# A change to a kernel

A Trainium2 kernel in raw Bass. Each change is traced through the code before it is run; then its result is given, and at the end why.

## The inputs

From the reference program:

~~~python
kernel_name = 'mk_gnn_resnorm_d2_gnn_r8_86a6dd'
~~~

The reference program's inputs, by name, type and shape:

~~~text
x: float32 [6250, 48]
src: int32 [200000]
dst: int32 [200000]
edge_attr_40: float32 [200000, 40]
edge_weight: float32 [200000]
node_type_119: int32 [6250]
node_vec: float32 [6250]
L1_gnn_W1: float32 [48, 40]
L1_gnn_b1: float32 [48]
L1_gnn_W2: float32 [48, 48]
L1_gnn_b2: float32 [48]
L1_gnn_emb: float32 [119, 32]
L1_gnn_adaptW: float32 [32, 32]
L1_gnn_gamma: float32 [48]
L1_gnn_beta: float32 [48]
~~~

## The kernel

This version passes the check below. Parts that the changes do not touch are left out, as marked.

~~~python
from contextlib import ExitStack, contextmanager
from math import pi
import concourse.bass as bass
from concourse import mybir
F32 = mybir.dt.float32
BF16 = mybir.dt.bfloat16
F16 = mybir.dt.float16
I32 = mybir.dt.int32
U32 = mybir.dt.uint32
ALU = mybir.AluOpType
ACT = mybir.ActivationFunctionType
AX = mybir.AxisListType.X
P = 128
# ... lines 14 to 16 left out
    def __init__(self, engine, sem, base=0):
        self.engine, self.sem, self.base, self.n = engine, sem, base, 0
# ... lines 19 to 24 left out
def gnn(nc, x, src, dst, edge_attr, edge_weight, node_type, node_vec, W1, b1, W2, b2, emb, adaptW, gamma, beta, out):
    N, H = x.shape
    E, R = edge_attr.shape
    G = emb.shape[1]
# ... lines 29 to 31 left out
    SP_ = 125
    SPW = 112
    assert 0 < SPW < SP_ - 1
    ST = E // SP_
    assert SP_ * ST == E
    WD = H + 1 + G
    with ExitStack() as ctx:
        def sb(name, shape, dt=F32, c=ctx):
            return c.enter_context(nc.sbuf_tensor(name, shape, dt))
# ... lines 41 to 43 left out
        def sem(name):
            while name in seen:
                name += "_"
            seen.add(name)
            return nc.alloc_semaphore(name=name)
# ... lines 49 to 75 left out
        HALO = P - AL
        SH = P // AL
        ER = -(-E // P)
        NT = emb.shape[0]
        ZW = 10 * P
        types_of = lambda g: (g * ZW, min((g + 1) * ZW, N))
        WT = 32
        WE = WT * P
        PW = H + 3
# ... lines 85 to 110 left out
        ident_b = sb("ident_b", [P, P], BF16)
# ... lines 112 to 144 left out
        def types_in(eng, zt, q, s_zt):
            a, b = types_of(q)
            eng.dma_start(zt[:, q % 2, 0:b - a], node_type.rearrange("(o n) -> o n", o=1)[:, a:b].to_broadcast([NT, b - a])).then_inc(s_zt[q % 2], 16)
        def setup(edges_in, first_memsets):
# ... lines 149 to 151 left out
            with nc.Block() as block, ExitStack() as c:
# ... lines 153 to 163 left out
                def _(dve):
# ... lines 165 to 181 left out
                    nc.vector.tensor_copy(ident_b[:, :], ident[:, :])
                    nc.vector.tensor_tensor(above_b[:, :], ones[:, :], below[:, :], ALU.subtract)
                    nc.vector.drain()
                    nc.vector.tensor_tensor(above_b[:, :], above_b[:, :], ident_b[:, :], ALU.subtract)
# ... lines 186 to 235 left out
                        pe.wait_ge(s_eTc, n)
                    for i in range(a, b):
                        x_ = nc.tensor.transpose(pt[:, (i - a) * P:(i - a + 1) * P], emb_n[:, i, :], ident[:, :])
                    x_.then_inc(s_eT, 1)
                    pe.wait_ge(s_eTc, n + 1)
                    if n:
                        pe.wait_ge(s_qc, n)
                    for i in range(a, b):
                        x_ = nc.tensor.matmul(pq[:, (i - a) * G:(i - a + 1) * G], eT[:, (i - a) * P:(i - a + 1) * P], awT[:, :])
                    x_.then_inc(s_q, 1)
            def copies(act):
                for n, (a, b) in enumerate(lots):
                    act.wait_ge(s_eT, n + 1)
                    if n:
                        act.wait_ge(s_q, n)
                    nc.scalar.activation(eT[:, 0:(b - a) * P], pt[:, 0:(b - a) * P], ACT.Copy).then_inc(s_eTc, 1)
                    act.wait_ge(s_q, n + 1)
                    nc.scalar.activation(dst_n[:, a:b, H + 1:WD], pq[:, 0:(b - a) * G].rearrange("p (s g) -> p s g", g=G), ACT.Copy).then_inc(s_qc, 1)
            return copies
        def cutoff(name, block, ew, cw, beside=None, behind=None):
            s_arg, s_sin = sem(name + "_arg"), sem(name + "_sin")
            def vector(dve):
                nc.vector.tensor_scalar(cw[:, :], ew[:, :], CUTOFF, None, ALU.min).then_inc(s_arg, 1)
                dve.wait_ge(s_sin, 1)
                nc.vector.tensor_scalar(ew[:, :], ew[:, :], CUTOFF, None, ALU.is_lt)
                nc.vector.tensor_scalar(cw[:, :], cw[:, :], 1.0, 0.5, ALU.add, ALU.mult)
                nc.vector.drain()
                nc.vector.tensor_tensor(cw[:, :], cw[:, :], ew[:, :], ALU.mult)
            @block.scalar
            def _(act):
                if beside:
                    beside(act)
                act.wait_ge(s_arg, 1)
                nc.scalar.activation(cw[:, :], cw[:, :], ACT.Sin, bias=halfpi[0:SP_, :], scale=-pi / CUTOFF).then_inc(s_sin, 1)
# ... lines 270 to 276 stand in the diff
                HI = QC + QC % 2
                KP = NR // 4
                NG = QC // QG
                PAIRS = -(-NB // 2)
                assert KP * 4 == NR and NT <= P and NG * 5 == PAIRS and QC >= 2 * KP // 2
                key_sb = sb("key_sb", [SP_, ST + HALO], I32, c)
                cw = sb("cw", [SP_, ST], F32, c)
                a_i = sb("a_i", [SP_, 2, NR], I32, c)
                a2 = sb("a2", [SP_, 2, NR, 2], BF16, c)
                io_i = sb("i_ioi", [P, P], I32, c)
                io_w = pair_k[:, :, :].rearrange("p n t -> p (n t)").bitcast(I32)[:, 0:NB * WT].rearrange("p (s j) -> p s j", j=WT)
                near = sb("near", [P, QC, P], I32, c)
                ohlo = near[0:SP_, :, :].rearrange("p n e -> p (n e)").bitcast(BF16)[:, 0:2 * KP * P].rearrange("p (u k l) -> p u k l", u=2, l=P)
                ohhi = pair_b[0:SP_, :, :].rearrange("p n t -> p (n t)")[:, 0:NR * HI].rearrange("p (k h) -> p k h", h=HI)
                above = sb("i_above", [P, P], F32, c)
                cnt = sb("cnt", [P, QC], F32, c)
                upto = sb("i_upto", [P, QC], F32, c)
                bound_i = sb("bound_i", [P, QC], I32, c)
                bound = sb("bound", [P, QC], F32, c)
                at_f = sb("at_f", [P, QC], F32, c)
                at_u = sb("at_u", [P, QC], U32, c)
                at_i = sb("at_i", [P, 3, QC], I32, c)
                type_i = sb("i_typei", [P, 1], I32, c)
                type_f = sb("i_typef", [P, 1], F32, c)
                ohz = sb("i_ohz", [NT, 2, ZW], BF16, c)
                etT = sb("i_etT", [G, NT], F32, c)
                tab = sb("i_tab", [NT, 3, 2, G], BF16, c)
                f_i = sb("f_i", [P, QG, P], I32, c)
                lane = sb("lane", [P, QG, P], BF16, c)
                dl = sb("dl", [P, QG, P], F32, c)
                is_d = sb("is_d", [P, 2, QG, P], BF16, c)
                off = sb("off", [P, QG, P], F32, c)
                combo = sb("combo", [P, QG, P], BF16, c)
                degp = sb("degp", [P, QC, GR], F32, c)
                bad = sb("bad", [P, 3], F32, c)
                pair = ew
                bad_row = win.pK
                pP = ps("pP", [P, 2, 1024], BF16, c)
                pC, pZ, pQ = win.pR, win.pG, win.pT
                s_dst, s_src, s_ew, s_et = s_edges
# ... lines 317 to 328 left out
                with nc.Block() as block:
                    def copies(act):
                        for g in range(NG):
                            cols = slice(g * QG * P, (g + 1) * QG * P)
                            act.wait_ge(s_tr, g + 1)
                            for n, to in enumerate((pair_b, pair_k)):
                                nc.scalar.activation(to[:, cols, :], pP[:, n, 0:QG * P].unsqueeze(2).to_broadcast([P, QG * P, 2]),
# ... lines 336 to 342 left out
                    def zero_first(act):
                        act.wait_ge(s_z, 1)
                        act.wait_ge(s_edge, 16 * (2 * SH + 1))
                        for n in range(DG):
                            act.dma_start(stretch(n), zero[:, :].unsqueeze(1)).then_inc(s_zd, 16)
# ... lines 348 to 351 left out
                    cut = cutoff("icut", block, ew, cw, None, behind)
                    @block.sync
                    def _(sp):
# ... lines 355 to 359 left out
                        sp.dma_start(shifted[:, E:ER * P].unsqueeze(0), key_sb[SP_ - 1:SP_, ST:ST + ER * P - E].unsqueeze(1).to_broadcast([1, SH, ER * P - E])).then_inc(s_edge, 16)
# ... lines 361 to 363 left out
                        for q in range(2, NG):
                            sp.wait_ge(s_ohz, q - 1)
                            types_in(sp, zt, q, s_zt)
                        sp.wait_ge(s_deg, 1)
                        with nc.allow_non_contiguous_dma(reason="a word per node"):
                            sp.dma_start(degT.rearrange("(c l d) -> l c d", l=P, d=GR), degp[:, :, :]).then_inc(s_degT, 16)
                        sp.wait_ge(s_st, 32)
                    @block.gpsimd
                    def _(pool):
                        nc.gpsimd.iota(io_i[:, :], pattern=[[1, P]], base=0, channel_multiplier=0).then_inc(s_io, 1)
                        nc.gpsimd.iota(type_i[:, :], pattern=[[0, 1]], base=0, channel_multiplier=1).then_inc(s_io, 1)
# ... lines 375 to 385 left out
                    def _(pe):
# ... lines 387 to 397 left out
                        nc.tensor.transpose(pQ[0:G, 0:NT], et[:, 0, :], ident[0:NT, 0:NT]).then_inc(s_eT, 1)
                        pe.wait_ge(s_eTc, 1)
                        nc.tensor.matmul(pQ[0:NT, P:P + G], etT[:, :], awT[:, :]).then_inc(s_q, 1)
                        pe.wait_ge(s_tab, 1)
                        for g in range(NG):
                            pe.wait_ge(s_pair, g + 1)
                            if g:
                                pe.wait_ge(s_cp[0], g)
                                pe.wait_ge(s_cp[1], g)
                            for n, what in enumerate((lane, combo)):
                                for j in range(QG):
                                    m = nc.tensor.transpose(pP[:, n, j * P:(j + 1) * P], what[:, j, :], ident_b[:, :])
                            m.then_inc(s_tr, 1)
                            for n in range(5 * g, 5 * g + 5):
                                pe.wait_ge(s_ohz, g + 1)
                                if n >= 2:
                                    pe.wait_ge(s_pzc, n - 1)
                                for b in nodes_of(n):
                                    at = b * P - g * ZW
                                    m = nc.tensor.matmul(pZ[:, n % 2, (b % 2) * 6 * G:(b % 2 + 1) * 6 * G], ohz[:, g % 2, at:at + P],
                                                         tab[:, :, :, :].rearrange("p t e g -> p (t e g)"))
                                m.then_inc(s_pz, 1)
                        pe.wait_ge(s_bad, 1)
                        nc.tensor.matmul(bad_row[0:1, 0:3], ones[:, 0:1], bad[:, :]).then_inc(s_badT, 1)
                    @block.vector
                    def _(dve):
                        dve.wait_ge(s_dst, 48)
                        dve.wait_ge(s_src, 48)
                        nc.vector.scalar_tensor_tensor(key_sb[:, :], dst_sb[:, :], 13, src_sb[:, :], ALU.logical_shift_left,
                                                       ALU.bitwise_or).then_inc(s_key, 1)
                        nc.vector.memset(bad[:, :], 0.0)
                        nc.vector.tensor_tensor(above[:, :], ones[:, :], below[:, :], ALU.subtract)
                        dve.wait_ge(s_io, 3)
# ... lines 431 to 436 stand in the diff
                        nc.vector.tensor_scalar(a_i[:, 1, :], dst_sb[:, 0:ST:AL], 8, None, ALU.logical_shift_right)
                        nc.vector.drain()
                        nc.vector.tensor_copy(a2[:, :, :, :], a_i[:, :, :].unsqueeze(3).to_broadcast([SP_, 2, NR, 2]))
                        nc.vector.drain()
                        twos = lambda n, m: io_k[0:SP_, 0:n].rearrange("p (a t) -> p a t", t=2).unsqueeze(1).to_broadcast([SP_, m, n // 2, 2])
                        nc.vector.tensor_tensor(ohhi[:, :, :].rearrange("p k (a t) -> p k a t", t=2), twos(HI, NR),
                                                a2[:, 1, :, :].unsqueeze(2).to_broadcast([SP_, NR, HI // 2, 2]), ALU.is_equal)
                        for q in range(4):
                            if q >= 2:
                                dve.wait_ge(s_lof, q - 1)
                            nc.vector.tensor_tensor(ohlo[:, q % 2, :, :].rearrange("p k (a t) -> p k a t", t=2), twos(P, KP),
                                                    a2[:, 0, q * KP:(q + 1) * KP, :].unsqueeze(2).to_broadcast([SP_, KP, P // 2, 2]),
                                                    ALU.is_equal).then_inc(s_lo, 1)
                        dve.wait_ge(s_lof, 4)
                        nc.vector.tensor_copy(cnt[:, :], pC[:, 0:QC])
                        nc.vector.drain()
                        nc.vector.tensor_tensor_scan(upto[:, :], ones[:, 0:QC], cnt[:, :], 0.0, ALU.mult, ALU.add)
                        nc.vector.drain()
                        nc.vector.tensor_tensor(upto[:, :], upto[:, :], cnt[:, :], ALU.subtract)
                        nc.vector.drain().then_inc(s_pre, 1)
                        dve.wait_ge(s_sum, 1)
                        nc.vector.tensor_scalar(at_f[:, :], pC[:, 64:64 + QC], -1.0, 0.0, ALU.add, ALU.max)
                        nc.vector.drain()
                        nc.vector.drain()
                        nc.vector.tensor_copy(at_i[:, 0, :], at_f[:, :])
                        nc.vector.drain()
                        nc.vector.tensor_scalar(at_i[:, 1, :], at_i[:, 0, :], SH - 1, None, ALU.bitwise_and)
                        nc.vector.tensor_scalar(at_i[:, 2, :], at_i[:, 0, :], SH.bit_length() - 1, None, ALU.logical_shift_right)
                        nc.vector.drain()
                        nc.vector.scalar_tensor_tensor(at_u[:, :], at_i[:, 1, :], float(ER), at_i[:, 2, :], ALU.mult, ALU.add).then_inc(s_at, 1)
                        nc.vector.memset(zero[:, :], 0.0).then_inc(s_z, 1)
                        dve.wait_ge(s_ew, 32)
                        cut(dve)
# ... lines 470 to 472 left out
                        def types(q):
                            a, b = types_of(q)
                            dve.wait_ge(s_zt[q % 2], 16 * (q // 2) + 16)
# ... lines 476 to 479 left out
                            nc.vector.tensor_scalar(ohz[:, q % 2, 0:b - a], zt[:, q % 2, 0:b - a], type_f[0:NT, :], None, ALU.is_equal)
# ... lines 481 to 483 left out
                        nc.vector.tensor_copy(et[:, 1, :], pQ[0:NT, P:P + G])
                        nc.vector.drain()
                        split(dve, [tab[:, t, :, :] for t in range(3)], et[:, :, :], lambda i: nc.vector.drain())
                        nc.vector.drain().then_inc(s_tab, 1)
                        types(1)
                        nc.vector.tensor_tensor(pair[:, 0:ST - 1], dst_sb[:, 0:ST - 1], dst_sb[:, 1:ST], ALU.is_gt)
                        nc.vector.tensor_tensor(bad[0:SP_ - 1, 1:2], dst_sb[0:SP_ - 1, ST - 1:ST], dst_sb[0:SP_ - 1, ST:ST + 1], ALU.is_gt)
# ... lines 491 to 496 left out
                        for g in range(NG):
# ... lines 498 to 502 left out
                            step(nc.vector.tensor_tensor(dl[:, :, :], f_i[:, :, :], bound[:, cols].unsqueeze(2).to_broadcast([P, QG, P]), ALU.subtract))
# ... lines 504 to 524 left out
        def edge_windows(c):
# ... lines 526 to 535 left out
            hid = sb("w_hid", [2 * H + 1, CT // 2, P], F32, c)
            f_i = sb("w_fi", [P, 5, WT], I32, c)
            d_f = sb("w_df", [P, WT], F32, c)
            base_e = sb("w_basee", [P, WT], F32, c)
            same = sb("w_same", [P, WT], BF16, c)
            diag = sb("w_diag", [P, P], BF16, c)
            before = sb("w_before", [P, P], BF16, c)
            label = sb("w_label", [P, 1], F32, c)
            held = sb("w_held", [P, 1], F32, c)
            whole = sb("w_whole", [P, 1], F32, c)
            carry = sb("w_carry", [P, NB], F32, c)
            firsts = sb("w_firsts", [P, NB], F32, c)
            ahead = sb("w_ahead", [P, 1], F32, c)
            meta = sb("w_meta", [P, WT, 3], F32, c)
            inv = sb("w_inv", [P, WT], F32, c)
            sx = sb("w_sx", [P, WT], F32, c)
            sxb = sb("w_sxb", [P, WT], BF16, c)
            dcol = sb("w_dcol", [P, 1], F32, c)
            home = sb("w_home", [P, WT], F32, c)
            rcol = sb("w_rcol", [P, 1], F32, c)
            io_s = sb("w_ios", [P, NB, WT], BF16, c)
            go_on = sb("w_goon", [P, WT], BF16, c)
            oh = sb("w_oh", [P, NB, WT], BF16, c)
            run = sb("w_run", [P, NB, WT], BF16, c)
            tot = sb("w_tot", [P, NB], BF16, c)
            to_here = sb("w_tohere", [P, P], BF16, c)
            rk = sb("w_rk", [P, NB, WT], BF16, c)
            rank = sb("w_rank", [P, WT], F32, c)
            rmax = sb("w_rmax", [P, 1], F32, c)
            pos = sb("w_pos", [P, WT], F32, c)
            slot = sb("w_slot", [P, WT], U32, c)
            pay = sb("w_pay", [P, WT, PW], F32, c)
            pT = ps("w_pT", [P, 512], c=c)
            pH = ps("w_pH", [P, 512], c=c)
            pG = ps("w_pG", [P, 2, 512], c=c)
            pR = ps("w_pR", [P, 512], c=c)
            pK = ps("w_pK", [P, 512], c=c)
            KS = 512 // WT
            seed = dram("seed", [CT * P, 4])
            s_init, s_kf, s_win, s_attr = sem("w_init"), sem("w_kf"), sem("w_win"), sem("w_attr")
            s_T, s_aT, s_h, s_hid, s_g = sem("w_T"), sem("w_aT"), sem("w_h"), sem("w_hid"), sem("w_g")
            s_pay, s_free = sem("w_pay"), sem("w_free")
            s_sc = [sem(f"w_sc{q}") for q in range(MC)]
            s_diag, s_lab, s_tot, s_off, s_ch = sem("w_diag"), sem("w_lab"), sem("w_tot"), sem("w_off"), sem("w_ch")
            s_pe, s_pool, s_sp = sem("w_pe"), sem("w_pool"), sem("w_sp")
            last_n = chunks[-1][1] - chunks[-1][0]
            def load_keys(sp, w):
                at = sp.value_load(block_at[0:1, bass.ds(w, 1)], min_val=0, max_val=E - WE)
                sp.wait_ge(s_kf, w + 1)
                sp.sem_inc(s_sp, 1)
                sp.dma_start(kwin[:, :], keyT[bass.ds(at, WE)].rearrange("(p j) -> p j", p=P)).then_inc(s_win, 16)
                sp.dma_start(cwin[:, :], cwT[bass.ds(at, WE)].rearrange("(p j) -> p j", p=P)).then_inc(s_win, 16)
                return at
            def load_attr(sp, w, at):
                sp.wait_ge(s_T, w * MC + MC)
                sp.sem_inc(s_sp, 1)
                sp.dma_start(attr[:, :, :], edge_attr[bass.ds(at, WE), :].rearrange("(p j) f -> p j f", p=P)).then_inc(s_attr, 16)
            def pool_start(pool):
                pool.wait_ge(s_init, 1)
                for n in range(last_n):
                    pool.dma_start(seed[n * P:(n + 1) * P, :], ones[:, 0:4]).then_inc(s_sc[MC - 1], 16)
                pool.wait_ge(s_sc[MC - 1], 16 * last_n)
                pool.sem_inc(s_free, MC - 1)
            def release(pool, w, q):
                v = (q - 1) % MC
                n = 16 * (chunks[v][1] - chunks[v][0])
                pool.wait_ge(s_sc[v], w * n + n)
                pool.sem_inc(s_free, 1)
            def scatter(pool, w, before_each=None, released=False):
                for q, (a, b) in enumerate(chunks):
                    pool.wait_ge(s_pay, w * MC + q + 3)
                    pool.sem_inc(s_pool, 1)
                    for t in range(a, b):
                        if before_each:
                            before_each(t)
# ... lines 611 to 651 left out
            def labels(pe, w):
                pe.wait_ge(s_diag, w + 1)
                nc.tensor.matmul(pR[:, P:2 * P], ones_w[:, :], diag[:, :]).then_inc(s_lab, 1)
            def offsets(pe, w):
                pe.wait_ge(s_tot, w + 1)
                nc.tensor.matmul(pR[:, 0:NB], before[:, :], tot[:, :]).then_inc(s_off, 1)
            def act_start(act):
                act.wait_ge(s_init, 1)
                nc.scalar.activation(hid[:, :, :].rearrange("h t e -> h (t e)"),
                                     ones[0:2 * H + 1, 0:1].to_broadcast([2 * H + 1, CT // 2 * P]), ACT.Copy).then_inc(s_hid, 1)
# ... lines 662 to 694 left out
            def fields(dve, w):
                step = window_chain(dve, w, 0)
                dve.wait_ge(s_win, w * 32 + 32)
                nc.vector.tensor_copy(meta[:, :, 0:1], cwin[:, :].unsqueeze(2))
# ... lines 699 to 706 left out
                step(nc.vector.tensor_scalar(diag[:, :], ident_b[:, :], d_f[:, 0:1], None, ALU.mult))
# ... lines 708 to 721 left out
                step(nc.vector.tensor_copy(pK[:, 0:KS * WT].rearrange("p (s j) -> p s j", j=WT), go_on[:, :].unsqueeze(1).to_broadcast([P, KS, WT])))
# ... lines 723 to 725 left out
                step(nc.vector.tensor_tensor(oh[:, :, :], io_s[:, :, :], sxb[:, :].unsqueeze(1).to_broadcast([P, NB, WT]), ALU.is_equal))
                assert step.n == 6
            def counts(dve, w):
                step = window_chain(dve, w, 6)
                flat = lambda t, a, b: t[:, a:b, :].rearrange("p s j -> p (s j)")
                for a in range(0, NB, KS):
                    b = min(a + KS, NB)
                    x_ = nc.vector.tensor_tensor_scan(flat(run, a, b), pK[:, 0:(b - a) * WT], flat(oh, a, b), 0.0, ALU.mult, ALU.add)
                step(x_)
                dve.wait_ge(s_lab, w + 1)
                nc.vector.scalar_tensor_tensor(before[:, :], pR[:, P:2 * P], label[:, :], to_here[:, :], ALU.is_equal, ALU.mult)
                step(nc.vector.tensor_tensor(firsts[:, :], carry[:, :], run[:, :, WT - 1], ALU.subtract))
                step(nc.vector.scalar_tensor_tensor(tot[:, :], firsts[:, :], last_p[:, :], run[:, :, WT - 1], ALU.mult, ALU.add))
                dve.sem_inc(s_tot, 1)
                assert step.n == 9
            def ranks(dve, w, part):
                step = window_chain(dve, w, {1: 9, 2: 10, 3: 13}[part])
                if part == 1:
                    dve.wait_ge(s_off, w + 1)
                    nc.vector.scalar_tensor_tensor(carry[:, :], pR[:, 0:NB], whole[:, :], run[:, :, WT - 1], ALU.mult, ALU.add)
                    step(nc.vector.tensor_tensor(rk[:, :, :], pR[:, 0:NB].unsqueeze(2).to_broadcast([P, NB, WT]),
                                                 same[:, :].unsqueeze(1).to_broadcast([P, NB, WT]), ALU.mult))
                if part == 2:
                    step(nc.vector.tensor_tensor(rk[:, :, :], rk[:, :, :], run[:, :, :], ALU.add))
                    step(nc.vector.tensor_tensor(rk[:, :, :], rk[:, :, :], oh[:, :, :], ALU.mult))
                    step(nc.vector.tensor_reduce(rank[:, :], rk[:, :, :].rearrange("p s j -> p j s"), AX, ALU.add))
                if part == 3:
                    nc.vector.tensor_reduce(rmax[:, :], rank[:, :], AX, ALU.max)
                    step(nc.vector.scalar_tensor_tensor(pos[:, :], rank[:, :], float(DG), home[:, :], ALU.mult, ALU.add))
                    step(nc.vector.tensor_tensor(rtop[:, :], rtop[:, :], rmax[:, :], ALU.max))
                    assert step.n == 15
            def rows_out(dve, w, q):
                a, b = chunks[q]
                step = window_chain(dve, w, 15 + q)
                dve.wait_ge(s_g, w * MC + q + 2)
                dve.wait_ge(s_free, w * MC + q + 1)
                nc.vector.tensor_copy(pay[:, a:b, H:PW], meta[:, a:b, :])
                nc.vector.tensor_copy(slot[:, a:b], pos[:, a:b])
                step(nc.vector.tensor_tensor(pay[:, a:b, 0:H], pG[:, q % 2, 0:(b - a) * H].rearrange("p (t f) -> p t f", f=H),
                                             meta[:, a:b, 0].unsqueeze(2).to_broadcast([P, b - a, H]), ALU.mult))
                dve.sem_inc(s_pay, 1)
            win = Windows()
            win.turns, win.chunks = MC + 2, MC
# ... lines 769 to 781 stand in the diff
            with ExitStack() as c:
                ohb = sb("ohb", [P, OB, PT, P], BF16, c)
# ... lines 784 to 789 stand in the diff
                s_st = [sem("a_st0"), sem("a_st1")]
                with nc.Block() as block:
                    MARKS = 2 * NBAT
                    @block.sync
                    def _(sp):
                        at_zd = 16 * DG
                        with sp.Fori(0, FILLED) as w:
                            at_w = win.load_keys(sp, w)
                            win.load_attr(sp, w, at_w)
                            sp.wait_ge(s_zd, w * 32 + at_zd)
                            sp.sem_inc(s_clear, 1)
                            for n in range(2):
                                sp.dma_start(stretch(2 * w + DG + n), zero[:, :].unsqueeze(1)).then_inc(s_zd, 16)
                        sp.wait_ge(s_zd, 16 * (DG + 2 * FILLED))
                        sp.wait_ge(s_degT, 16)
                        node_in(sp, x_sb, x, s_node)
                        sp.dma_start(gb[:, 0, :], gamma.rearrange("(o n) -> o n", o=1).to_broadcast([P, H])).then_inc(s_node, 16)
                        sp.dma_start(gb[:, 1, :], beta.rearrange("(o n) -> o n", o=1).to_broadcast([P, H])).then_inc(s_node, 16)
                        with nc.allow_non_contiguous_dma(reason="a word per node"):
                            node_in(sp, mult.rearrange("p (b o) -> p b o", o=1), node_vec.rearrange("(n o) -> n o", o=1), s_node)
                            node_in(sp, z_sb.rearrange("p (b o) -> p b o", o=1), node_type.rearrange("(n o) -> n o", o=1), s_node)
                            sp.dma_start(deg[:, :], degT.rearrange("(b p) -> p b", p=P)).then_inc(s_degT, 16)
                        with sp.Fori(FILLED, W0) as w:
                            at_w = win.load_keys(sp, w)
                            win.load_attr(sp, w, at_w)
                            sp.sem_inc(s_clear, 1)
                        sp.wait_ge(s_degT, 32)
                        sp.wait_ge(s_node, 16 * 8)
                    @block.gpsimd
                    def _(pool):
                        with pool.Fori(0, W0 - 1) as w:
                            pool.wait_ge(s_clear, w + 1)
                            def in_single(t):
                                pool.wait_ge(s_turn, w * MARKS + (10 + t * MARKS // WT))
                                pool.sem_inc(s_poolgo, 1)
                            win.scatter(pool, w, in_single)
# ... lines 826 to 832 stand in the diff
                            nc.vector.tensor_tensor(ohb[:, b % OB, :, :].rearrange("p q (a t) -> p q a t", t=2), twos(P),
                                                    pair_b[:, at, :].unsqueeze(2).to_broadcast([P, PT, P // 2, 2]), ALU.is_equal)
# ... lines 835 to 840 stand in the diff
                                if turn == 0:
                                    win.fields(dve, w)
                                if turn == 3:
                                    win.counts(dve, w)
                                if 8 <= turn < 11:
                                    win.ranks(dve, w, turn - 7)
                                if 11 <= turn < 15:
# ... lines 848 to 853 stand in the diff
                            pe.sem_inc(s_turn, 1)
                            for g in range(2):
                                n = 2 * b + g
                                pe.wait_ge(s_ev, D * (2 * NBAT) + n + 1)
                                for j in range(PT // 2):
                                    m = nc.tensor.matmul(pA[:, n % 2, j * KG:(j + 1) * KG], ohb[:, b % OB, g * (PT // 2) + j, :],
                                                         ohk[:, b % OB, g * (PT // 2) + j, :])
                                m.then_inc(s_grp, 1)
                        with pe.Fori(0, W0) as w:
                            for turn in range(MARKS):
                                batch(2 * w + turn // NBAT, turn % NBAT)
                                if turn % 2 and turn // 2 < win.turns:
                                    win.pe_parts(pe, w, turn // 2)
                                if turn == 0:
                                    win.labels(pe, w)
                                if turn == 4:
                                    win.offsets(pe, w)
                        pe.sem_inc(s_turn, 2 * MARKS)
                    @block.scalar
                    def _(act):
                        for u in range(2):
                            act.dma_start(adjT[u, :, 0:P], zero[:, 0:P // 2].bitcast(BF16)).then_inc(s_st[u], 16)
                        act.sem_inc(s_ev, 2)
                        def block_out(D, u, it, parts):
                            for n in range(2 * NBAT):
                                act.wait_ge(s_grp, D * (2 * NBAT) + n + 1 + 2 * OB)
                                if n == 0:
                                    act.wait_ge(s_st[u], it * 16 + 16)
                                nc.scalar.activation(adj[:, u, :, n * PT:(n + 1) * PT].rearrange("p s (j d) -> p s j d", d=GR),
                                                     pA[:, n % 2, 0:PT // 2 * KG].rearrange("p (j s d) -> p s j d", s=NB, d=GR), ACT.Copy).then_inc(s_ev, 1)
                                if n % 2:
                                    parts(n // 2)
                            act.wait_ge(s_ev, D * (2 * NBAT) + 2 * NBAT + 2)
                            act.dma_start(adjT[bass.ds(D, 1), :, :].rearrange("o p f -> p (o f)"),
# ... lines 888 to 902 left out
        def layer_norm_parts(name, t, tmp):
            s_var, s_std = sem(name + "_var"), sem(name + "_std")
            wide = lambda a: a[:, :].unsqueeze(2).to_broadcast([P, NB, H])
# ... lines 906 to 924 left out
        def propagate(win, h_all):
# ... lines 926 to 930 left out
            with ExitStack() as c:
# ... lines 932 to 947 left out
                wide = lambda a, n: a.unsqueeze(2).to_broadcast([P, n, H])
# ... lines 949 to 1081 left out
        def convolve(agg, dst_h, h_all, spare):
            with ExitStack() as c:
# ... lines 1084 to 1150 left out
                with nc.Block() as block:
                    @block.sync
                    def _(sp):
                        def load_rows(S, u):
                            for g in range(ND // DG):
                                sp.dma_start(rows[:, u, g * DG:(g + 1) * DG, :].rearrange("p d w -> p (d w)").unsqueeze(1),
# ... lines 1157 to 1163 left out
                        def spread_lanes(S, c_, first):
# ... lines 1165 to 1168 left out
                            sp.dma_start(lanes[:, c_, 0:n], laneT[bass.ds(S, 1), 2 * CUT[c_] * P:2 * CUT[c_ + 1] * P].to_broadcast([P, n])).then_inc(s_lb[c_], 16)
# ... lines 1170 to 1204 left out
                    def _(dve):
                        dr = lambda i: nc.vector.drain()
                        def take_ends(S, u, first, turn):
# ... lines 1208 to 1214 left out
                            nc.vector.tensor_copy(sl2[:, u, :, :], rows[:, u, 0:NB, H + 1:H + 2].to_broadcast([P, NB, 2])).then_inc(s_ends, 1)
# ... lines 1216 to 1224 left out
                        nc.vector.tensor_copy(dst_h[:, :, H:W1c], mult[:, :].unsqueeze(2))
                        nc.vector.tensor_tensor(dst_h[:, :, 0:H], x_sb, mult[:, :].unsqueeze(2).to_broadcast([P, NB, H]), ALU.mult)
# ... lines 1227 to 1237 left out
                        twos = io_b[:, :].rearrange("p (a t) -> p a t", t=2)
                        def sources(it, k, i):
# ... lines 1240 to 1243 left out
                            nc.vector.tensor_tensor(ohs[:, c_, 0:n, :].rearrange("p j (a t) -> p j a t", t=2), twos.unsqueeze(1).to_broadcast([P, n, P // 2, 2]),
                                                    sl2[:, u, CUT[c_]:CUT[c_ + 1], :].unsqueeze(2).to_broadcast([P, n, P // 2, 2]), ALU.is_equal).then_inc(s_oh, 1)
# ... lines 1246 to 1329 left out
                    def _(pe):
                        def turn_lanes(S):
                            pe.wait_ge(s_ends, S + 1)
                            nc.tensor.transpose(pLT[0:2 * NB, :], ends[:, :], ident_b[:, :]).then_inc(s_LT, 1)
# ... lines 1334 to 1411 left out
        bcast = lambda a: a[:, :].unsqueeze(2).to_broadcast([P, NB, H])
        def norm0_block(h, tmp, dst_n, store=(), beside=None):
            ln, ln_s = layer_norm_parts("ln0", x_sb[:, :, :], tmp)
            def first_norm(dve):
# ... lines 1416 to 1418 left out
                nc.vector.tensor_copy(dst_n[:, :, H:H + 1], mult[:, :].unsqueeze(2))
# ... lines 1420 to 1444 left out
        def final_block(agg, v, h, tmp, load=None, beside=None, behind=None):
            ln1, ln1s = layer_norm_parts("ln1", v, tmp)
            ln2, ln2s = layer_norm_parts("ln2", h, tmp)
            def last(dve):
                nc.vector.tensor_scalar(s1[:, :], agg[:, :, H], 1e-8, None, ALU.max)
                nc.vector.drain()
                nc.vector.reciprocal(s2[:, :], s1[:, :])
                nc.vector.drain()
                nc.vector.tensor_tensor(v, agg[:, :, 0:H], bcast(s2), ALU.mult)
                nc.vector.drain()
                nc.vector.tensor_tensor(v, v, x_sb[:, :, :], ALU.add)
                nc.vector.drain()
                ln1(dve)
                nc.vector.tensor_tensor(v, v, gb[:, 0, :].unsqueeze(1).to_broadcast([P, NB, H]), ALU.mult)
                nc.vector.drain()
                nc.vector.tensor_tensor(v, v, gb[:, 1, :].unsqueeze(1).to_broadcast([P, NB, H]), ALU.add)
                nc.vector.drain()
                nc.vector.tensor_tensor(h, v, x_sb[:, :, :], ALU.add)
                nc.vector.drain()
                ln2(dve)
            def last_s(act):
                ln1s(act)
                ln2s(act)
            node_block("final", last, last_s, load=load, beside=beside, behind=behind, store=[
                (out[0:(NB - 1) * P, :].rearrange("(b p) w -> p b w", p=P), h[:, 0:NB - 1, :]),
                (out[(NB - 1) * P:N, :], h[0:LAST, NB - 1, :])])
        def fast_path():
            with ExitStack() as c:
                h_all = sb("h_all", [P, ND, H], F32, c)
                with ExitStack() as w:
                    with own_semaphores():
                        win = edge_windows(w)
                        with ExitStack() as pairs:
                            zero = sb("zero", [P, NB * PW], F32, pairs)
# ... lines 1479 to 1484 stand in the diff
                                src_sb = sb("src_sb", [SP_, ST + HALO], I32, first)
                                ew = sb("ew", [SP_, ST], F32, first)
                                et = sb("i_et", [NT, 2, G], F32, first)
                                zt = sb("i_zt", [NT, 2, ZW], I32, first)
                                s_halo = sem("first_halo")
                                s_zt = [sem("first_zt0"), sem("first_zt1")]
                                s_edges = [sem("first_dst"), sem("first_src"), sem("first_ew"), sem("first_et")]
                                def far_halo():
                                    nc.vector.memset(dst_sb[:, ST:ST + HALO], FAR)
                                    nc.vector.memset(src_sb[:, ST:ST + HALO], 0)
                                    nc.vector.drain().then_inc(s_halo, 1)
                                def edges_in(act):
                                    act.wait_ge(s_halo, 1)
                                    for tile, table, s in ((dst_sb, dst, s_edges[0]), (src_sb, src, s_edges[1])):
                                        for a, b in ((0, SPW), (SPW, SP_ - 1)):
                                            act.dma_start(tile[a:b, :], bass.AP(table.tensor, a * ST, [[ST, b - a], [1, ST + HALO]])).then_inc(s, 16)
                                        act.dma_start(tile[SP_ - 1:SP_, 0:ST], table[E - ST:E].rearrange("(o n) -> o n", o=1)).then_inc(s, 16)
                                    for a, b in ((0, SPW), (SPW, SP_)):
                                        act.dma_start(ew[a:b, :], edge_weight.rearrange("(p j) -> p j", p=SP_)[a:b, :]).then_inc(s_edges[2], 16)
                                    act.dma_start(et[:, 0, :], emb).then_inc(s_edges[3], 16)
                                    for q in range(2):
                                        types_in(act, zt, q, s_zt)
# ... lines 1507 to 1515 stand in the diff
                with own_semaphores():
                    convolve(agg, dst_h, h_all, h_all[:, :, :].rearrange("p s f -> p (s f)"))
                with own_semaphores(), ExitStack() as t:
                    tmp, v = sb("f_tmp", [P, NB, H], F32, t), sb("f_v", [P, NB, H], F32, t)
                    beside, behind = order_flags(t)
                    final_block(agg, v[:, :, :], h_all[:, 0:NB, :], tmp[:, :, :], beside=beside, behind=behind)
        def general_path():
            with ExitStack() as c:
                sb_ = lambda name, shape, dt=F32: sb(name, shape, dt, c)
                h_sb, u_sb, v_sb = sb_("h_sb", [P, NB, H]), sb_("u_sb", [P, NB, H]), sb_("v_sb", [P, NB, H])
                g_sb, dinv = sb_("g_sb", [P, NB, H]), sb_("g_dinv", [P, NB])
                zrow = sb_("zrow", [P, NB, H + 1])
                ew, cw = sb_("g_ew", [SP_, ST]), sb_("g_cw", [SP_, ST])
                src_sb, dst_sb = sb_("g_src", [SP_, ST], I32), sb_("g_dst", [SP_, ST], I32)
                kf, ku, su = sb_("kf", [SP_, 1]), sb_("ku", [SP_, 1], U32), sb_("su", [SP_, 1], U32)
                wf, wu, cwc = sb_("wf", [SP_, 1]), sb_("wu", [SP_, 1], U32), sb_("cwc", [SP_, 1])
                diag, eq, dup = sb_("diag", [SP_, SP_]), sb_("eq", [SP_, SP_]), sb_("dup", [SP_, SP_])
                rows, cur = sb_("rows", [SP_, H + 1]), sb_("cur", [SP_, H + 1])
                dstrow, srcrow, prod, ad = sb_("dstrow", [SP_, WD]), sb_("srcrow", [SP_, G]), sb_("prod", [SP_, G]), sb_("ad", [SP_, 1])
                attr, attrT, hid = sb_("attr", [SP_, R]), sb_("attrT", [R, SP_]), sb_("hid", [H + 1, SP_])
                pk, psum_rows, pa, ph, pg = (ps(n, [P, 512], F32, c) for n in ("pk", "psum_rows", "pa", "ph", "pg"))
                def zero_table(name, table, W):
                    s = sem(name)
                    with nc.Block() as block:
                        @block.sync
                        def _(sp):
                            sp.dma_start(nodes(table), zrow[:, :, 0:W]).then_inc(s, 16)
                            sp.wait_ge(s, 16)
                def add_pass(name, table, W, key, other, messages):
                    s_free = sem(name + "_free")
                    s_key = sem(name + "_key")
                    s_go = sem(name + "_go")
                    s_gath = [sem(f"{name}_gath{n}") for n in range(3 if messages else 2)]
# ... lines 1549 to 1642 left out
                with own_semaphores():
                    s_ld, s_z = sem("g_ld"), sem("g_z")
                    with nc.Block() as block:
                        cut = cutoff("gcut", block, ew, cw)
                        @block.sync
                        def _(sp):
                            sp.wait_ge(s_z, 1)
                            node_in(sp, x_sb, x, s_ld)
                            sp.dma_start(src_sb[:, :], src.rearrange("(p j) -> p j", p=SP_)).then_inc(s_ld, 16)
                            sp.dma_start(dst_sb[:, :], dst.rearrange("(p j) -> p j", p=SP_)).then_inc(s_ld, 16)
                            sp.dma_start(ew[:, :], edge_weight.rearrange("(p j) -> p j", p=SP_)).then_inc(s_ld, 16)
# ... lines 1654 to 1662 left out
                with own_semaphores():
                    node_block("ones", fill_ones, store=[(nodes(gT), u_sb[:, :, :])])
                    zero_table("zero_deg", sumT, H)
                    add_pass("deg", sumT, H, dst_sb, src_sb, False)
# ... lines 1667 to 1678 left out
                with nc.Fori(0, STEPS):
                    with own_semaphores():
                        zero_table("zero", sumT, H)
                        add_pass("prop", sumT, H, dst_sb, src_sb, False)
# ... lines 1683 to 1695 left out
                with own_semaphores():
                    zero_table("zero_agg", aggT, H + 1)
                    add_pass("conv", aggT, H + 1, src_sb, dst_sb, True)
# ... lines 1699 to 1721 left out
~~~

## The check

Each version is built for the chip and then run in the instruction-level simulator with its race detector on. The run must end, and the outputs must be finite and agree with the reference within bounds. A version can fail by a data race, a semaphore race, a deadlock, NaN or inf, wrong values, a read of memory that it has not written, or a refusal by the build. The simulator fills memory that was never written with NaN and refuses most reads of bytes that still belong to an earlier tile. The race detector takes semaphore waits and drains, with what follows from them, as order. Queue order serves between TensorE's matmuls and transposes, except in the row-tile case below; on another engine it does not order a compute instruction's write after an earlier compute instruction's read, whatever the distance. It also counts as data races, when nothing orders them, two engines on one PSUM bank and 32-partition quadrant, reads included; two matmuls from different row tiles of one tiling mode into one bank and quadrant; and two Pool instructions in which different Q7 cores both read or both write the same 16 partitions, the cores being counted from each operand's start partition. A wait on an engine's compute instruction covers its earlier compute instructions. Most reads of SBUF or PSUM bytes last written under another tensor's name are refused, padding included.

## Change 1, to the kernel above

~~~diff
--- before.py
+++ after.py
@@ -270,7 +270,7 @@
                 if behind:
                     behind(act)
             return vector
-        def index_edges(pair_k, pair_b, zero, win, io_k, dst_sb, src_sb, ew, et, zt, s_edges, s_zt, s_zd, s_degT):
+        def index_edges(pair_k, pair_b, zero, win, io_k, io_r, dst_sb, src_sb, ew, et, zt, s_edges, s_zt, s_zd, s_degT):
             with ExitStack() as c:
                 NR = ST // AL
                 QG = 5
@@ -431,6 +431,7 @@
                         nc.vector.tensor_copy(bound[:, :], bound_i[:, :])
                         nc.vector.tensor_copy(io_k[:, :], io_i[:, :])
                         nc.vector.tensor_copy(type_f[:, :], type_i[:, :])
+                        nc.vector.tensor_copy(io_r[:, :], type_i[:, :].to_broadcast([P, P]))
                         nc.vector.drain()
                         nc.vector.tensor_tensor(above[:, :], above[:, :], ident[:, :], ALU.subtract)
                         nc.vector.tensor_scalar(a_i[:, 0, :], dst_sb[:, 0:ST:AL], 1, P - 1, ALU.logical_shift_right, ALU.bitwise_and)
@@ -769,13 +770,14 @@
             win.io_s, win.rtop, win.dtop, win.pT = io_s, rtop, dtop, pT
             win.labels = labels
             win.pG, win.pR, win.pK = pG, pR, pK
+            win.pIO = pR[:, 2 * P:2 * P + P // 2].bitcast(BF16)
             win.load_keys, win.load_attr = load_keys, load_attr
             win.pool_start, win.scatter, win.release, win.pool_end = pool_start, scatter, release, pool_end
             win.pe_start, win.pe_parts, win.offsets = pe_start, pe_parts, offsets
             win.act_start, win.act_parts = act_start, act_parts
             win.dve_start, win.fields, win.counts, win.ranks, win.rows_out = dve_start, fields, counts, ranks, rows_out
             return win
-        def adjacency(win, pair_k, pair_b, zero, io_k, s_zd, s_degT):
+        def adjacency(win, pair_k, pair_b, zero, io_r, s_zd, s_degT):
             NBAT = 8
             PT = GB // NBAT
             OB = 8
@@ -784,6 +786,7 @@
                 ohk = sb("ohk", [P, OB, PT, KG], BF16, c)
                 adj = sb("adj", [P, 2, NB, P], BF16, c)
                 pA = ps("pA", [P, 2, 512], c=c)
+                s_pio = sem("a_pio")
                 s_clear, s_turn, s_poolgo = sem("a_clear"), sem("a_turn"), sem("a_poolgo")
                 s_node = sem("a_node")
                 s_oh, s_grp, s_ev = sem("a_oh"), sem("a_grp"), sem("a_ev")
@@ -826,7 +829,7 @@
                         win.release(pool, W0 - 1, 0)
                     @block.vector
                     def _(dve):
-                        twos = lambda n: io_k[:, 0:n].rearrange("p (a t) -> p a t", t=2).unsqueeze(1).to_broadcast([P, PT, n // 2, 2])
+                        twos = lambda n: win.pIO[:, 0:n].rearrange("p (a t) -> p a t", t=2).unsqueeze(1).to_broadcast([P, PT, n // 2, 2])
                         def one_hots(D, b):
                             at = bass.ds(D * GB + b * PT, PT)
                             dve.wait_ge(s_grp, D * (2 * NBAT) + 2 * b + 2)
@@ -835,6 +838,7 @@
                             last = nc.vector.tensor_tensor(ohk[:, b % OB, :, :].rearrange("p q (a t) -> p q a t", t=2), twos(KG),
                                                            pair_k[:, at, :].unsqueeze(2).to_broadcast([P, PT, KG // 2, 2]), ALU.is_equal)
                             last.then_inc(s_oh, 1)
+                        dve.wait_ge(s_pio, 1)
                         with dve.Fori(0, W0) as w:
                             for turn in range(MARKS):
                                 one_hots(2 * w + turn // NBAT, turn % NBAT)
@@ -848,6 +852,7 @@
                                     win.rows_out(dve, w, turn - 11)
                     @block.tensor
                     def _(pe):
+                        nc.tensor.transpose(win.pIO, io_r[:, :], ident_b[:, :]).then_inc(s_pio, 1)
                         pe.sem_inc(s_grp, 2 * OB)
                         def batch(D, b):
                             pe.wait_ge(s_oh, D * NBAT + b + 1)
@@ -1479,6 +1484,7 @@
                             pair_k = sb("pair_k", [P, QC * P, 2], BF16, pairs)
                             pair_b = sb("pair_b", [P, QC * P, 2], BF16, pairs)
                             io_k = sb("io_k", [P, P], BF16, pairs)
+                            io_r = sb("io_r", [P, P], BF16, pairs)
                             s_zd, s_degT = sem("first_zd"), sem("first_degT")
                             with ExitStack() as first:
                                 dst_sb = sb("dst_sb", [SP_, ST + HALO], I32, first)
@@ -1507,9 +1513,9 @@
                                 with own_semaphores():
                                     setup(edges_in, far_halo)
                                 with own_semaphores():
-                                    index_edges(pair_k, pair_b, zero, win, io_k, dst_sb, src_sb, ew, et, zt, s_edges, s_zt, s_zd, s_degT)
+                                    index_edges(pair_k, pair_b, zero, win, io_k, io_r, dst_sb, src_sb, ew, et, zt, s_edges, s_zt, s_zd, s_degT)
                             with own_semaphores():
-                                adjacency(win, pair_k, pair_b, zero, io_k, s_zd, s_degT)
+                                adjacency(win, pair_k, pair_b, zero, io_r, s_zd, s_degT)
                         propagate(win, h_all)
                 agg = sb("n_agg", [P, NB, H + 1], F32, c)
                 dst_h = sb("n_dst", [P, NB, H + 1], F32, c)
~~~

### Trace

1. Hunks, in order.
- Signature of `index_edges`: gains `io_r`.
- Its vector stream: one added `tensor_copy(io_r, type_i broadcast [P, P])`.
- `edge_windows`: `win.pIO = pR[:, 2 * P:2 * P + P // 2].bitcast(BF16)`, fp32 columns 256 to 319 of `pR`, as 128 bf16 columns.
- Signature of `adjacency`: `io_k` becomes `io_r`.
- New semaphore `s_pio`.
- `twos` reads `win.pIO` (PSUM) in place of `io_k` (SBUF).
- VectorE: `dve.wait_ge(s_pio, 1)` before its loop.
- TensorE: a transpose of `io_r` into `win.pIO`, incrementing `s_pio`.
- `fast_path`: new SBUF tensor `io_r` [P, P] BF16, 256 bytes a partition; two call sites altered.

2. Is `io_r` filled properly? `type_i` comes from `iota(type_i, pattern=[[0, 1]], base=0, channel_multiplier=1).then_inc(s_io, 1)`, so it holds p. VectorE passes `dve.wait_ge(s_io, 3)` before the group of copies, and the neighbouring `type_f` copy reads the same source. The broadcast gives `io_r[p, j] = p`; values up to 127 are exact in bf16. The copy is followed by `nc.vector.drain()`, and its neighbours write `io_k` and `type_f`, not `io_r`. The TensorE read is in a later Block, that of `adjacency`. All 128 x 128 elements are written under the name `io_r`. This closes.

3. Is the transpose legal and its result right? The input is bf16 [128, 128], the identity `ident_b` is bf16 and was made in `setup`, and the output is bf16 [128, 128] in PSUM. The Trainium skill's PSUM page says a transpose writes the input dtype uncast, and that pairs of 2-byte slots land properly for a unit step with even runs on a 4-byte boundary. Column 256 fp32 starts at byte 1024 and the run is 128 elements, so each lands at its own address. The value is `out[i, j] = io_r[j, i] = j`, the same table as `io_k`. The result is right.

4. Is the new VectorE operand legal? `tensor_tensor` takes `twos(P)` from PSUM and `pair_b[:, at, :]` from SBUF, writing `ohb` in SBUF. Only one tensor input is in PSUM, which the PSUM page allows, and bf16 reads at element-aligned addresses are allowed. The second call has `twos(KG)` with `pair_k`, likewise one PSUM input. Partition steps come from dim 0. No refusal follows from these lines.

5. Does data in `pIO` survive the loop? `pR` is one [P, 512] fp32 tensor, a whole 2 KiB bank. Later writers of it in `adjacency` are `labels`, into `pR[:, P:2 * P]` (columns 128 to 255), and `offsets`, into `pR[:, 0:NB]`. Neither names columns 256 to 319. Their `first_mm` clears written-bits of the bank, not data. Nothing accumulates onto `pIO`, so its bytes stay. The values would be correct if no access collided.

6. Semaphore count for `s_pio`: one increment by the transpose, one wait of 1 outside `Fori`. The transpose stands before `pe.sem_inc(s_grp, 2 * OB)` and waits on nothing in this Block, so VectorE is released. There is no cycle here, and the first VectorE read of `pIO` is ordered after the transpose.

7. Bank sharing is the next question: can VectorE read `pIO` while TensorE writes elsewhere in `pR`? The bank and all four quadrants are the same, because `labels` writes 128 partitions and `one_hots` reads 128. Disjoint columns do not help: the PSUM page states that a different address in the same bank and quadrant still collides, and the check counts it.

8. Trace for w = 0, `labels`. VectorE turn 0: `one_hots(0, 0)`, then `win.fields(dve, 0)`, which makes `diag`; the increment of `s_diag` stands in lines left out, but TensorE waits for it. TensorE turn 0: `batch(0, 0)`, then `win.labels(pe, 0)`: `pe.wait_ge(s_diag, w + 1)`, that is 1, then `matmul(pR[:, P:2 * P], ...)`, incrementing `s_lab`. The turn 0 reads of `pIO` come before `diag` on VectorE, so the wait covers them.

9. VectorE turn 1: `one_hots(0, 1)` waits `s_grp >= D * 16 + 2 * b + 2 = 0 + 2 + 2 = 4`. TensorE already gave `s_grp` 16 through `pe.sem_inc(s_grp, 2 * OB)`, with OB = 8, so this wait passes at once. Turn 2 waits 6, turn 3 waits 8; both pass at once as well. The wait that covers the labels matmul is `dve.wait_ge(s_lab, w + 1)` in `counts`, and `counts` runs at turn 3 after `one_hots(0, 3)`. So the reads of `pIO` in turns 1, 2 and 3 precede that wait.

10. Could the other direction order them? TensorE's labels matmul follows only `s_diag >= 1`, met in turn 0, and the waits of `batch(0, 0)`: `s_oh >= 1` and its `s_ev` counts. `s_oh >= 2` is asked by `batch(0, 1)`, which comes after `labels`. So neither the matmul follows the reads of turns 1 to 3 nor do these reads follow the matmul. The pair is unordered on one bank and quadrant.

11. A middle trip repeats it. For w = 5, D = 10, turn 1: the wait is `s_grp >= 164`. With the starting 16, this needs 148 group increments, 74 batches, so batches 0 to 73 of TensorE. The labels of w = 5 stand after batch 80, so again the wait says nothing of that matmul. The last w has the same offsets.

12. `offsets` has the same fault. TensorE turn 4: `pe.wait_ge(s_tot, w + 1)`, whose increment VectorE gives in `counts` at turn 3, then `matmul(pR[:, 0:NB], ...)`. VectorE waits on `s_off` only in `ranks` part 1, at turn 8, after `one_hots` of turns 4 to 8. At w = 0, turn 8 (D = 1, b = 0) waits `s_grp >= 18`, which is batch 0, ahead of the offsets matmul. The later wait on `s_off` cannot order earlier reads.

13. Was this pair present before? `twos` then read `io_k` in SBUF, and the printed VectorE accesses of `pR` in `counts` and `ranks` are guarded by `s_lab` and `s_off`. The change puts a reader into every turn outside those guards.

14. Remaining places. `propagate` begins after the `adjacency` Block. The 256 extra bytes of SBUF are small and the total cannot be formed from the printed lines. ScalarE's printed work in `adjacency` reads `pA`; lines 888 to 902 are left out.

15. Weighing: the table's values, dtypes and first-write order hold. The unordered bank access of steps 9 and 10 is there in every window, since no printed wait joins the labels matmul to the reads of turns 1 to 3; step 12 adds a second pair. No earlier refusal appears. The forecast is a data race reported as a PSUM bank conflict on `w_pR`.

Verdict before the run: it fails with a data race (chance of passing: 4 in 100).

### Result

The version failed with a data race.

~~~text
PsumBankConflict: PSUM bank conflict (core 0): DVE READ(w_pR) and the earlier PE WRITE(w_pR) both use PSUM bank 4, partitions 0-31, and nothing orders them: the earlier instruction is PE instruction #219 and engine DVE is only synchronized with PE instructions through #210.
Prior Instruction I-1771 :  PE Matmult wait:S[w_diag]>=R[PE_tmp_1768] out=[dt.float32@w_pR_set+128:[[512, 128], [1, 128]]] in=[dt.bfloat16@w_diag_set:[[128, 128], [1, 128]], dt.bfloat16@ones_w_set:[[128, 128], [1, 128]]] start_tensor_calc=True stop_tensor_calc=True tile_size=(128, 128) tile_position=(0, 0)  update:S[w_lab]++1
Current Instruction I-1414 : DVE TensorTensor out=[dt.bfloat16@ohb_set+1024:[[8192, 128], [1, 1024]]] in=[dt.bfloat16@w_pR_set+512:[[1024, 128], [0, 8], [1, 128]], dt.bfloat16@pair_b_set:R[DVE_tmp_1421][[6400, 128], [2, 8], [0, 64], [1, 2]]] op=AluOpType.is_equal 
~~~

## Trying a fix

Steps 9 and 10 found this: PE #219 (I-1771, `w_pR_set+128`, updating `w_lab`) is the labels matmul; DVE I-1414 reads `w_pR_set+512` in `one_hots`, synchronized only through #210. The iota needs a bank without later TensorE writes; VectorE's `pK` serves, also removing step 12's pair.

~~~diff
--- before.py
+++ after.py
@@ -572,5 +572,5 @@
             pR = ps("w_pR", [P, 512], c=c)
             pK = ps("w_pK", [P, 512], c=c)
-            KS = 512 // WT
+            KS = (512 - P // 2) // WT
             seed = dram("seed", [CT * P, 4])
             s_init, s_kf, s_win, s_attr = sem("w_init"), sem("w_kf"), sem("w_win"), sem("w_attr")
@@ -771,5 +771,5 @@
             win.labels = labels
             win.pG, win.pR, win.pK = pG, pR, pK
-            win.pIO = pR[:, 2 * P:2 * P + P // 2].bitcast(BF16)
+            win.pIO = pK[:, KS * WT:KS * WT + P // 2].bitcast(BF16)
             win.load_keys, win.load_attr = load_keys, load_attr
             win.pool_start, win.scatter, win.release, win.pool_end = pool_start, scatter, release, pool_end
~~~

`KS` becomes 14, so `fields` writes columns 0 to 447 of `pK` and the transposed table keeps 448 to 511. The transpose precedes every printed `pK` access in `adjacency` through `s_pio`; later ones are VectorE's own. `counts` loops by `KS`, and whole blocks of `WT` keep each scan right. Likely no left-out line has another engine on `pK` there or needs 16 blocks; that remains the risk. Chance of passing: 82 in 100.

The patched version passed the check.

The pass confirms that the table fits beside the `go_on` copy in `pK` and that no left-out access collides there, which the forecast could only call likely. The patched version was not run on a chip. The patch cures the fault: it moves the table to another bank and adds no wait. It gives up 64 columns of the `pK` copy, with `KS` falling from 16 to 14. No run tested either hunk alone.

## Why change 1 failed

The deciding rule, from the check and the Trainium skill's PSUM page, is that order between two engines goes by bank and quadrant, not by columns. Before the change `twos` read `io_k` in SBUF, which kept these reads off every PSUM bank.

A run on a chip would go wrong where the two overlap: the PSUM page measured `PSUM_COLLISION` and wrong reads for this engine pair.

The trace in hindsight. Steps 9 and 10 decided it, and both hold. The message's `ohb_set+1024` is slot 1, so turn 1 or turn 9; turn 9 comes after the wait on `s_lab`, which leaves turn 1. The recounts of steps 11 and 12 hold too.

Step 5's list of writers rests in part on the left-out body of `pe_parts`, and step 8 on the left-out increment of `s_diag`. The result settles that no unseen wait orders the turn 1 read.

Step 12's `offsets` pair was not reported, and no run tested it by itself. The patched version lacks it, since its `one_hots` no longer read `pR`. The result of change 1 had already settled what step 14 left open, that the 256 extra bytes of SBUF fit.

To carry over. When a constant table moves from SBUF into spare columns of a PSUM tensor, list every other engine's access to that bank in the 32-partition quadrants that the table's reads touch, whatever its columns, and check that waits order each against every read of the table. Subtract initial semaphore credit before counting a wait as order.
